# A change to a kernel

A Trainium2 kernel in raw Bass. Each change is traced through the code before it is run; then its result is given, and at the end why.

## The inputs

The reference program's inputs, by name, type and shape:

~~~text
x: float32 [4096, 512]
adj: float32 [4096, 4096]
L0_gnn_W: float32 [512, 512]
L0_gnn_b: float32 [512]
L0_gnn_src_proj: float32 [1, 8, 64]
L0_gnn_trg_proj: float32 [1, 8, 64]
L1_gnn_Wks: float32 [8, 512, 64]
L1_gnn_Wqs: float32 [8, 512, 64]
L1_gnn_Wvs: float32 [8, 512, 64]
L1_gnn_Wo: float32 [8, 64, 512]
~~~

## The kernel

This version passes the check below. Parts that the changes do not touch are left out, as marked.

~~~python
import math
from contextlib import ExitStack
import concourse.bass as bass
from concourse import mybir
F32 = mybir.dt.float32
F16 = mybir.dt.float16
BF16 = mybir.dt.bfloat16
ALU = mybir.AluOpType
ACT = mybir.ActivationFunctionType
AX = mybir.AxisListType
P = 128
N = 4096
F = 512
H = 8
D = 64
HP = H // 2
NT = N // P
KC = F // P
QB = 512
NB = N // QB
SUB = QB // P
# ... lines 22 to 26 left out
QK_SCALE = 256.0
W_SCALE = 256.0
H_SCALE = 16.0
TERMS = ((0, 0), (0, 1), (1, 0))
C_ROW = 4096.0
CREDIT = 2 * HP * NT
T_FLOOR = -70.0
VK = 2 * D + 2
VL = D + 2
MASK_FLOOR = -32768.0 * QK_SCALE * QK_SCALE * D ** 0.5
def layer0_project(nc, T, DR):
    CW = N // 2
    CH = N // CW
    CHUNKS = SUB * CH
# ... lines 41 to 43 left out
        def sb(name, shape, dt=F32):
            return ctx.enter_context(nc.sbuf_tensor(name, shape, dt))
        def pb(name, shape, dt=F32):
            return ctx.enter_context(nc.psum_tensor(name, shape, dt))
        def sem(name):
            return ctx.enter_context(nc.semaphore("a_" + name))
# ... lines 50 to 68 left out
        eps = sb("a_eps", [P, 1])
# ... lines 70 to 74 left out
        tp = [pb(f"a_tp{i}", [P, QB]) for i in range(2)]
# ... lines 76 to 84 left out
        s_x = [sem(f"x_in{i}") for i in range(2)]
        s_rank = sem("chunk_ranked")
# ... lines 87 to 93 left out
        s_eps = sem("eps")
# ... lines 95 to 326 left out
                            mm = nc.tensor.transpose(tq[:, u, :], st[:, u * P:(u + 1) * P], T["identf"][0:2 * H, 0:2 * H])
# ... lines 328 to 330 left out
def layer0_attention(nc, T, DR):
    PAIR = 2
# ... lines 333 to 339 left out
    BANKS = HP + 1
    COPY_STEP, STORE_LOAD = 1, 13
    CW = N // 4
    CHUNKS = SUB * N // CW
    ROW_RING = 2
    RANK_STEPS = [3 + 3 * ci // 2 for ci in range(CHUNKS)]
# ... lines 346 to 352 stand in the diff
    FIN_LAG = 2
# ... lines 354 to 357 left out
    with ExitStack() as ctx:
        def sb(name, shape, dt=F32):
            return ctx.enter_context(nc.sbuf_tensor(name, shape, dt))
        def pb(name, shape, dt=F32):
            return ctx.enter_context(nc.psum_tensor(name, shape, dt))
        def sem(name):
            return ctx.enter_context(nc.semaphore("b_" + name))
# ... lines 365 to 381 left out
        nlim = sb("b_nlim", [P, 2, SUB])
# ... lines 383 to 396 left out
        s_G = sem("max_of_r_and_u")
# ... lines 398 to 405 left out
        s_x = sem("x_in")
        s_lim = sem("limits_negated")
        s_srow = [sem(f"mask_piece_in{i}") for i in range(2)]
        s_ms = sem("row_masks")
# ... lines 410 to 418 left out
        s_rank = sem("chunk_ranked")
# ... lines 420 to 450 left out
            def load_diagonals(nb):
                for s in range(SUB):
                    at = bass.ds(nb * QB + s * P, P)
                    sp.dma_start(dg[:, s, :], DR["adjT"][at, at]).then_inc(s_dg, 16)
# ... lines 455 to 566 left out
        def _(act):
# ... lines 568 to 608 left out
            def mask_row(nb, par, j):
# ... lines 610 to 615 left out
                s = j // (N // SW)
                nc.scalar.activation(mrow[:, n % 2, :], srow[:, n % 2, :], ACT.Identity, bias=nlim[:, par, s:s + 1],
                                     scale=MASK_SCALE).then_inc(s_ms, 1)
            def copy_acc(nb, b):
                if b == 0:
                    act.wait_ge(s_used, nb * NT + NT)
                    act.wait_ge(s_turn, nb * BANKS + BANKS)
                nc.scalar.activation(oT[:, b, :], banks[b][:, :], ACT.Copy).then_inc(s_copy, 1)
# ... lines 624 to 632 stand in the diff
                        for ahead in range(SIGN_AHEAD):
# ... lines 634 to 636 left out
                    mask_row(nb, par, m)
                    if m == DIAG_SIGN:
                        act.wait_ge(s_diag, nb * 3 + 2)
# ... lines 640 to 645 stand in the diff
            for b in range(BANKS):
                copy_acc(NB - 1, b)
        @block.vector
        def _(dve):
            nc.vector.memset(den[:, :], 0.0).then_inc(s_set, 1)
            dve.sem_inc(s_o, 1)
            nc.vector.tensor_scalar(nu[:, :, :], T["u"][:, :, HV:H], -1.0, None, ALU.mult).then_inc(s_set, 1)
            def finish(nb, b):
                dve.wait_ge(s_turn, nb * BANKS + (b + 1 + BANKS))
# ... lines 655 to 661 left out
                nc.vector.tensor_tensor(o[:, hp % 2, :, :].rearrange("p s (x d) -> p s x d", x=2),
                                        turned[:, :].rearrange("p (s x d) -> p s x d", s=SUB, x=2),
                                        rden[:, :, hp, :].unsqueeze(3).to_broadcast([P, SUB, 2, D]), ALU.mult).then_inc(s_o, 1)
            def rank_chunk(nb, ci):
                s, c = divmod(ci, N // CW)
                dve.wait_ge(s_row[ci % ROW_RING], nb * (16 * CHUNKS // ROW_RING) + 16 * (ci // ROW_RING + 1))
                nc.vector.reduce_max(part[:, s, c:c + 1], rows[:, ci % ROW_RING, :], AX.X).then_inc(s_rank, 1)
# ... lines 669 to 682 stand in the diff
                        dve.wait_ge(s_R[par], half * (16 * H) + 16 * H)
# ... lines 684 to 686 left out
                    for h in range(HV):
                        nc.vector.scalar_tensor_tensor(out=PT[:, m % P_STEPS, h, :], in0=R[:, par, h, :],
                                                       scalar=T["u"][:, m, h:h + 1], in1=A[m % A_RING][:, :],
                                                       op0=ALU.max, op1=ALU.mult).then_inc(s_P, 1)
# ... lines 691 to 698 stand in the diff
                                                ALU.max).then_inc(s_diag, 1)
# ... lines 700 to 702 left out
            for b in range(BANKS):
# ... lines 704 to 715 left out
                    mm = nc.tensor.transpose(turned[:, s * P:(s + 1) * P], oT[:, (b - 1) % BANKS, s * P:(s + 1) * P], T["identf"][:, :])
# ... lines 717 to 743 left out
def layer1_project(nc, T, DR):
    RING = 4
    UNSCALE = QK_SCALE / (W_SCALE * H_SCALE)
    PAIRS = 2 * HP
    with ExitStack() as ctx:
        def sb(name, shape, dt=F32):
            return ctx.enter_context(nc.sbuf_tensor(name, shape, dt))
        def pb(name, shape, dt=F32):
# ... lines 752 to 757 stand in the diff
        W = [sb(f"c_w{x}", [P, KC, F]) for x in "qkv"]
        WS = [sb(f"c_w{x}S", [P, 2, KC, F], F16) for x in "qkv"]
# ... lines 760 to 764 left out
        eps = sb("c_eps", [P, 1])
        hi = sb("c_hi", [P, RING, QB], F16)
        lo = sb("c_lo", [P, RING, QB], F16)
        vt = sb("c_vt", [P, SUB, H, VK], F16)
        tp = [pb(f"c_tp{i}", [P, QB]) for i in range(KC)]
        qp = [pb(f"c_qp{i}", [P, QB]) for i in range(2)]
        vp = [pb(f"c_vp{i}", [P, F]) for i in range(2)]
# ... lines 772 to 778 stand in the diff
        s_wh = sem("weights_high")
# ... lines 780 to 784 left out
        s_hi = sem("hi")
# ... lines 786 to 792 stand in the diff
        block = ctx.enter_context(nc.Block())
        @block.sync
# ... lines 795 to 800 stand in the diff
            for g in range(NB):
                for j in range(PAIRS):
                    sp.wait_ge(s_lo, g * PAIRS + (j + 1))
# ... lines 804 to 813 stand in the diff
        def in_blocks(eng, body):
# ... lines 815 to 817 left out
        def _(pool):
            def load_x(g, s):
                pool.dma_start(xg[:, s, :], DR["x1"][g * QB + s * P:g * QB + (s + 1) * P, :]).then_inc(s_x[s], 16)
# ... lines 821 to 829 stand in the diff
                    load_x(g, s)
        @block.vector
        def _(dve):
            def bn(g, s):
                dve.wait_ge(s_x[s], g * 16 + 16)
# ... lines 835 to 839 left out
            def norm(g):
# ... lines 841 to 843 left out
                nc.vector.scalar_tensor_tensor(out=nmr[:, :], in0=mv[:, :, 0], scalar=-1.0, in1=rstd[:, :],
                                               op0=ALU.mult, op1=ALU.mult).then_inc(s_chain, 1)
            def low_weights(i):
# ... lines 847 to 852 stand in the diff
            low_weights(0)
            norm(0)
            def body(g, last):
                for c in range(KC):
                    dve.wait_ge(s_hTh, g * KC + (c + 1))
                    nc.vector.scalar_tensor_tensor(out=hT[:, 1, c, :], in0=tp[c][:, :], scalar=H_SCALE, in1=hT[:, 0, c, :],
                                                   op0=ALU.mult, op1=ALU.subtract).then_inc(s_hT, 1)
                if g == 0:
                    low_weights(1)
                for j in range(PAIRS):
                    if g == 0 and j == 2:
                        low_weights(2)
# ... lines 865 to 870 stand in the diff
                        aggregate(g + 1)
                    if not last and j == SUB + 1:
                        norm(g + 1)
                for s in range(SUB):
                    dve.wait_ge(s_vh, g * SUB + (s + 1))
# ... lines 876 to 882 stand in the diff
                act.wait_ge(s_mv, g * SUB + SUB)
                nc.scalar.activation(std[:, :], mv[:, :, 1], ACT.Sqrt, bias=eps[:, :]).then_inc(s_std, 1)
            def relu(g, s):
                if s == 0:
                    act.wait_ge(s_chain, (g + 1) * (SUB + 2))
                nc.scalar.activation(h[:, s, :], xg[:, s, :], ACT.Relu, bias=nmr[:, s:s + 1],
                                     scale=rstd[:, s:s + 1]).then_inc(s_h, 1)
# ... lines 890 to 897 left out
            def body(g, last):
                for c in range(KC):
                    act.wait_ge(s_tp, g * KC + (c + 1))
                    nc.scalar.activation(hT[:, 0, c, :], tp[c][:, :], ACT.Copy, scale=H_SCALE).then_inc(s_hTh, 1)
                if g == 0:
                    high_weights(1)
                for j in range(PAIRS):
                    if g == 0 and j == 2:
                        high_weights(2)
                    act.wait_ge(s_qout[j % RING], g * (32 * PAIRS // RING) + 32 * (j // RING + 1))
                    act.wait_ge(s_qp, g * PAIRS + (j + 1))
                    nc.scalar.activation(hi[:, j % RING, :], qp[j % 2][:, :], ACT.Copy, scale=UNSCALE).then_inc(s_hi, 1)
# ... lines 910 to 916 stand in the diff
                    nc.scalar.activation(vt[:, s, :, 0:D], vp[s % 2][:, :].rearrange("p (h k) -> p h k", h=H), ACT.Copy,
                                         scale=UNSCALE).then_inc(s_vh, 1)
                    if not last:
                        relu(g + 1, s)
            in_blocks(act, body)
# ... lines 922 to 932 stand in the diff
                    mm.then_inc(s_tp, 1)
                pe.wait_ge(s_hT, g * KC + 2 * KC)
                for j in range(PAIRS):
# ... lines 936 to 940 left out
                    for c in range(KC):
                        for a, b in TERMS:
# ... lines 943 to 948 stand in the diff
                    pe.wait_ge(s_v, g * SUB + (s + 1))
# ... lines 950 to 952 left out
                                                  start=(c == 0 and a == b == 0), stop=(c == KC - 1 and a == 1))
# ... lines 954 to 959 stand in the diff
    STEPS = HP * NT
    LAG = 2
    BANKS = 3
    F_RING, H_RING = 4, 8
    H_STEPS = H_RING // 2
    GROUPS = 4
    PER = NT // GROUPS
    MC = N // QB
    GUARDS = 2 * SUB * MC
    M1_USES = HP + SUB
    MASK_OPS = 2 + SUB
# ... lines 971 to 976 left out
    COPY_STEP, NORM_STEP, TURN_STEP, BACK_STEP, WO_STEP, STORE_STEP = LAG, 3, 5, 7, 11, 28
# ... lines 978 to 984 left out
        first = sum(guard_count(k) for k in range(mb))
        return range(first, first + guard_count(mb))
    assert sum(guard_count(mb) for mb in range(NT)) == GUARDS
    ROW_FREE = [(HP - 2) * NT + next(m for m in range(NT) if 2 * MC * (s + 1) - 1 in guards_of(m)) + 1 for s in range(SUB)]
# ... lines 989 to 993 left out
    def masked_by_vector(t):
# ... lines 995 to 1000 stand in the diff
        return sum(by_pool(k) == by_pool(t) for k in range(t + 1))
    with ExitStack() as ctx:
        def sb(name, shape, dt=F32):
            return ctx.enter_context(nc.sbuf_tensor(name, shape, dt))
        def pb(name, shape, dt=F32):
# ... lines 1006 to 1020 stand in the diff
        oN = sb("d_oN", [P, 2, HP, QB], F16)
        woS = sb("d_woS", [P, 2, HP, F], F16)
        xr = sb("d_xr", [P, SUB, F])
# ... lines 1024 to 1031 stand in the diff
        only = sb("d_only", [P, 2])
        idh = sb("d_idh", [P, P], F16)
        idm = sb("d_idm", [P, P], BF16)
        sc = [pb(f"d_sc{i}", [P, QB]) for i in range(BANKS)]
        gd = [pb(f"d_gd{i}", [P, QB]) for i in range(2)]
# ... lines 1037 to 1052 stand in the diff
        s_low = sem("low_by_vector")
        s_lowp = sem("low_by_gpsimd")
        s_used = sem("steps_used")
        s_G = sem("guard_scores")
        s_gm = sem("guard_max")
        s_cm = sem("row_max")
# ... lines 1059 to 1065 left out
        s_x = sem("const_and_x1_in")
        s_out = sem("out_stored")
        block = ctx.enter_context(nc.Block())
        def load_ka(sp, par, hp, i):
            cols = slice(i * PER * P, (i + 1) * PER * P)
            for x in range(2):
                row = (2 * hp + x) * D
                sp.dma_start(KA[0:D, par, x, cols], DR["kh"][row:row + D, cols]).then_inc(s_KA[par][i], 16)
                sp.dma_start(KA[D:P, par, x, cols], DR["kl"][row:row + D, cols]).then_inc(s_KA[par][i], 16)
        def load_q(sp, hp, nb):
            for x in range(2):
                row = (2 * hp + x) * D
                for half in range(2):
                    sp.dma_start(QA[half * D:(half + 1) * D, hp, x, :], DR["qh"][row:row + D, bass.ds(nb * QB, QB)]).then_inc(s_Q[hp], 16)
                sp.dma_start(QL[0:D, hp, x, :], DR["ql"][row:row + D, bass.ds(nb * QB, QB)]).then_inc(s_Q[hp], 16)
        def load_kb(sp, hp, i):
            cols = slice(i * PER * P, (i + 1) * PER * P)
            for x in range(2):
                row = (2 * hp + x) * D
# ... lines 1085 to 1089 left out
        def load_diagonals(sp, nb):
            for s in range(SUB):
                rows = bass.ds(nb * QB + s * P, P)
                sp.dma_start(dblk[:, s, :], DR["adj"][rows, bass.ds(nb * QB + s * P, P)]).then_inc(s_dblk, 16)
        def load_mr(sp, nb, s):
            sp.dma_start(MR[:, s, :], DR["mr"][bass.ds(nb * QB + s * P, P), :]).then_inc(s_MR[s], 16)
        def load_mt(sp, nb, i):
            cols = slice(i * PER * QB, (i + 1) * PER * QB)
            sp.dma_start(MT[:, i * PER:(i + 1) * PER, :].rearrange("p m n -> p (m n)"),
# ... lines 1099 to 1119 stand in the diff
                sp.wait_ge(s_out, nb * 16 + 16)
            def body(nb, first):
                for hp in range(HP):
                    nxt = (hp + 1) % HP
                    for mb in range(NT):
                        step = hp * NT + mb
                        if mb == Q_STEP:
                            sp.wait_ge(s_S, nb * TILES + (hp * PAIR + CREDIT))
                            load_q(sp, (hp + 2) % HP, nb if hp < HP - 2 else (nb + 1) % NB)
# ... lines 1129 to 1146 left out
                        for s in range(SUB):
                            if step == ROW_FREE[s]:
                                sp.wait_ge(s_gm, (nb * HP + HP - 1) * GUARDS + 2 * MC * (s + 1))
                                load_mr(sp, (nb + 1) % NB, s)
                        if step == STORE_STEP:
# ... lines 1152 to 1155 left out
                            sp.dma_start(xr[:, :, :], DR["x1"][bass.ds(nb * QB, QB), :].rearrange("(s p) f -> p s f", p=P)).then_inc(s_x, 16)
            for nb in range(NB):
                body(nb, nb == 0)
# ... lines 1159 to 1165 stand in the diff
                sp.wait_ge(s_KB[i], 32 * (HP * NB + 1))
                sp.wait_ge(s_V[i], 16 * (HP * NB + (1 if i < GROUPS - 1 else 0)))
                sp.wait_ge(s_MT[i], 16 * (NB + (1 if i < GROUPS - 1 else 0)))
            for s in range(SUB):
                sp.wait_ge(s_MR[s], 16 * (NB + 1))
        def split(eng, engine, nb, t):
            engine.wait_ge(s_P, nb * TILES + (CREDIT + t + 1))
            eng.tensor_tensor(PL[:, t % H_RING, :], PF[:, t % F_RING, :], PH[:, t % H_RING, :],
# ... lines 1174 to 1183 stand in the diff
                for t in range(TILES):
                    if by_pool(t):
# ... lines 1186 to 1192 stand in the diff
            act.sem_inc(s_ac, 1)
            def copy_acc(nb, hp):
                act.wait_ge(s_used, nb * STEPS + ((hp + 1) * NT + H_STEPS))
                act.wait_ge(s_oN, 2 * (nb * HP + hp) + 1)
                nc.scalar.activation(oC[:, 0, :, :].rearrange("p s k -> p (s k)"), acc[0][:, 0:SUB * K], ACT.Copy).then_inc(s_ac, 1)
            def body(nb, first):
                for hp in range(HP):
                    for mb in range(NT):
                        if mb == COPY_STEP:
# ... lines 1202 to 1220 left out
        def _(dve):
            nc.vector.tensor_copy(only[D:D + 2, :], T["identf"][D:D + 2, D:D + 2]).then_inc(s_set, 1)
            nc.vector.tensor_scalar(idm[:, :], T["identf"][:, :], -MASK_FLOOR, None, ALU.mult).then_inc(s_set, 1)
# ... lines 1224 to 1228 left out
            def mask_setup(run, nb):
                nc.vector.tensor_scalar(brow[:, :], T["amax"][:, bass.ds(nb * SUB, SUB)], 1.0, None,
                                        ALU.max).then_inc(s_mk, 1)
                dve.wait_ge(s_dblk, run * (16 * SUB) + 16 * SUB)
                nc.vector.tensor_tensor(dblk[:, :, :], dblk[:, :, :], T["identf"][:, :].unsqueeze(1).to_broadcast([P, SUB, P]),
                                        ALU.max).then_inc(s_mk, 1)
            def mask_diagonal(run, nb, s):
                if s == 0:
                    dve.wait_ge(s_mk, run * MASK_OPS + 2)
                dve.wait_ge(s_MR[s], run * 16 + 16)
                nc.vector.tensor_scalar(MR[:, s, bass.ds(nb * QB + s * P, P)], dblk[:, s, :], brow[:, s:s + 1], MASK_FLOOR,
                                        ALU.is_lt, ALU.mult).then_inc(s_mk, 1)
            def guard(it, gi, mask_count=None):
                s, x, c = gi // (2 * MC), gi // MC % 2, gi % MC
                if mask_count is not None:
                    dve.wait_ge(s_mk, mask_count)
                if gi >= 2 or not isinstance(it, int):
                    dve.wait_ge(s_gm, it * GUARDS + (gi - 1))
                dve.wait_ge(s_G, it * GUARDS + (gi + 1))
                nc.vector.tensor_tensor_reduce(out=junk[:, gi % 2, :], in0=gd[gi % 2][:, :], in1=MR[:, s, c * QB:(c + 1) * QB],
# ... lines 1249 to 1258 stand in the diff
                    nc.vector.tensor_scalar(QL[D:D + 2, hp, x, :], gd[0][D:D + 2, :], shift[D:D + 2, :], only[D:D + 2, x:x + 1],
                                            ALU.add, ALU.mult).then_inc(s_crowc, 1)
            def copy_acc(nb, hp):
                dve.wait_ge(s_used, nb * STEPS + ((hp + 1) * NT + H_STEPS))
                nc.vector.tensor_copy(oC[:, 1, :, :].rearrange("p s k -> p (s k)"), acc[1][:, 0:SUB * K]).then_inc(s_acv, 1)
            def normalise(nb, hp):
# ... lines 1265 to 1268 left out
                nc.vector.tensor_tensor(oR[:, :, :].rearrange("p s (x d) -> p x s d", x=2), oC[:, :, :, 0:D],
                                        rd[:, :, :, :].to_broadcast([P, 2, SUB, D]), ALU.mult).then_inc(s_oN, 1)
            def copy_turned(nb, hp):
                dve.wait_ge(s_m1w, nb * M1_USES + (hp + 2))
                nc.vector.tensor_scalar(oN[:, 0, hp, :], misc1[:, :], O_SCALE, None, ALU.mult).then_inc(s_oNh, 1)
                dve.wait_ge(s_oNh, nb * HP + (hp + 1))
                nc.vector.scalar_tensor_tensor(out=oN[:, 1, hp, :], in0=misc1[:, :], scalar=O_SCALE, in1=oN[:, 0, hp, :],
# ... lines 1276 to 1282 stand in the diff
            def finish(nb, hp, mb):
                if mb == COPY_STEP:
                    copy_acc(nb, hp)
# ... lines 1286 to 1288 left out
                    copy_turned(nb, hp)
# ... lines 1290 to 1303 stand in the diff
            def body(nb, first):
                for hp in range(HP):
                    for mb in range(NT):
# ... lines 1307 to 1309 left out
                        elif not first:
# ... lines 1311 to 1343 left out
        def _(pe):
            pe.sem_inc(s_S, CREDIT)
            pe.sem_inc(s_used, H_STEPS)
            pe.sem_inc(s_m1w, 1)
            def guard(it, nxt, gi, count, blk):
                par = nxt % 2
                s, x, c = gi // (2 * MC), gi // MC % 2, gi % MC
# ... lines 1351 to 1357 stand in the diff
                                 start=True, stop=True).then_inc(s_G, 1)
            def crow(it):
                pe.wait_ge(s_cm, 2 * it + 2)
                for s in range(SUB):
                    mm = nc.tensor.matmul(gd[0][D:D + 2, s * P:(s + 1) * P], cmh[:, s, :], idh[:, :], start=True, stop=True,
                                          tile_position=(0, D))
                mm.then_inc(s_crow, 1)
            def scores(nb, hp, mb, x):
                par, t = hp % 2, hp * PAIR + 2 * mb + x
# ... lines 1367 to 1403 left out
                    mm = nc.tensor.transpose(misc1[:, s * P:(s + 1) * P], oR[:, s, :], T["identf"][:, :])
# ... lines 1405 to 1414 left out
            def finish(nb, hp, mb):
                if mb == TURN_STEP:
                    turn(nb, hp)
# ... lines 1418 to 1428 stand in the diff
                    for mb in range(NT):
                        step = hp * NT + mb
                        if mb == 0:
# ... lines 1432 to 1438 stand in the diff
                            if hp == 0:
                                pe.wait_ge(s_MT[mb // PER], nb * 16 + 16)
                        guards = list(guards_of(mb))
                        it, nxt, count = nb * HP + (hp + 1), (hp + 1) % HP, nb * 2 + (hp + 1) // 2
                        blk = nb if hp < HP - 1 else nb + 1
                        scores(nb, hp, mb, 0)
                        for gi in guards[:1]:
                            guard(it, nxt, gi, count, blk)
# ... lines 1447 to 1467 left out
def build(nc, DR):
    with ExitStack() as ctx:
        def sb(name, shape, dt=F32):
            return ctx.enter_context(nc.sbuf_tensor(name, shape, dt))
        T = {
            "identf": sb("identf", [P, P]),
            "amax": sb("amax", [P, NT]),
        }
        with ExitStack() as layer0:
            def sb0(name, shape, dt=F32):
                return layer0.enter_context(nc.sbuf_tensor(name, shape, dt))
            T["V"] = sb0("V0", [P, NT, H, D + 2])
# ... lines 1480 to 1483 left out
            T["s_am"] = layer0.enter_context(nc.semaphore("am_in0"))
            T["s_R"] = layer0.enter_context(nc.semaphore("r_in0"))
# ... lines 1486 to 1491 stand in the diff
            ("qh", (F, N), F16), ("ql", (F, N), F16), ("kh", (F, N), F16), ("kl", (F, N), F16)]
# ... lines 1493 to 1511 left out
    DR = {k[3:]: nc.dram_tensor(k, v.shape, mybir.dt.from_np(v.dtype), kind="ExternalInput").ap() for k, v in arrays.items()}
# ... lines 1513 to 1516 left out
~~~

## The check

Each version is built for the chip and then run in the instruction-level simulator with its race detector on. The run must end, and the outputs must be finite and agree with the reference within bounds. A version can fail by a data race, a semaphore race, a deadlock, NaN or inf, wrong values, a read of memory that it has not written, or a refusal by the build. The simulator fills memory that was never written with NaN and refuses most reads of bytes that still belong to an earlier tile. The race detector takes semaphore waits and drains, with what follows from them, as order. Queue order serves between TensorE's matmuls and transposes, except in the row-tile case below; on another engine it does not order a compute instruction's write after an earlier compute instruction's read, whatever the distance. It also counts as data races, when nothing orders them, two engines on one PSUM bank and 32-partition quadrant, reads included; two matmuls from different row tiles of one tiling mode into one bank and quadrant; and two Pool instructions in which different Q7 cores both read or both write the same 16 partitions, the cores being counted from each operand's start partition. A wait on an engine's compute instruction covers its earlier compute instructions. Most reads of SBUF or PSUM bytes last written under another tensor's name are refused, padding included.

## Change 1, to the kernel above

~~~diff
--- before.py
+++ after.py
@@ -346,7 +346,6 @@
     ROW_LOADS = [4 + 3 * ci // 4 for ci in range(CHUNKS)]
     AMAX_LOAD = 15
     SW = N // 8
-    LIMIT_STEP = NT - 3
     PIECES = SUB * N // SW
     MASK_SCALE = 2.0 ** 58
     TURN_STEPS = (3, 5, 7, 9, 11)
@@ -624,9 +623,6 @@
             def body(nb, half, par, first, last):
                 for m in range(NT):
                     exp_adj(nb, m, first)
-                    if m == COPY_STEP and not first:
-                        for b in range(BANKS):
-                            copy_acc(nb - 1, b)
                     move_rows(nb * PIECES + m)
                     max_lifted(nb, half, par, m)
                     if m == 0:
@@ -640,6 +636,9 @@
                         if not first:
                             act.wait_ge(s_md, nb * (16 * SUB))
                         nc.scalar.activation(MD[:, :, :], dg[:, :, :], ACT.Sign).then_inc(s_diag, 1)
+                    if m == COPY_STEP and not first:
+                        for b in range(BANKS):
+                            copy_acc(nb - 1, b)
             load_row(0)
             each_block(act, body)
             store_row(NB * PIECES - 1)
@@ -669,14 +668,6 @@
                 if ci == CHUNKS - 1:
                     dve.wait_ge(s_rank, nb * (CHUNKS + 1) + CHUNKS)
                     nc.vector.reduce_max(T["amax"][:, bass.ds(nb * SUB + SUB, SUB)], part[:, :, :], AX.X).then_inc(s_rank, 1)
-            def limits(nb):
-                if nb:
-                    dve.wait_ge(s_rank, nb * (CHUNKS + 1))
-                if nb >= 2:
-                    dve.wait_ge(s_ms, (nb - 1) * PIECES)
-                nc.vector.tensor_scalar(nlim[:, nb % 2, :], T["amax"][:, nb * SUB:(nb + 1) * SUB], 1.0, -MASK_SCALE,
-                                        ALU.max, ALU.mult).then_inc(s_lim, 1)
-            limits(0)
             def body(nb, half, par, first, last):
                 for m in range(NT):
                     if m == 0:
@@ -691,8 +682,12 @@
                     for ci in range(CHUNKS):
                         if not last and m == RANK_STEPS[ci]:
                             rank_chunk(nb, ci)
-                    if m == LIMIT_STEP and not last:
-                        limits(nb + 1)
+                    if m == 0:
+                        if nb:
+                            dve.wait_ge(s_rank, nb * (CHUNKS + 1))
+                            dve.wait_ge(s_ms, nb * PIECES - PIECES)
+                        nc.vector.tensor_scalar(nlim[:, par, :], T["amax"][:, nb * SUB:(nb + 1) * SUB], 1.0, -MASK_SCALE,
+                                                ALU.max, ALU.mult).then_inc(s_lim, 1)
                     if m == DIAG_MAX:
                         dve.wait_ge(s_dg, nb * (16 * SUB) + 16 * SUB)
                         nc.vector.tensor_tensor(dg[:, :, :], dg[:, :, :], T["identf"][:, :].unsqueeze(1).to_broadcast([P, SUB, P]),
@@ -752,6 +747,11 @@
             return ctx.enter_context(nc.psum_tensor(name, shape, dt))
         def sem(name):
             return ctx.enter_context(nc.semaphore("c_" + name))
+        KA, QA, QL, KB, MR, dblk, brow, gm, junk = (T[name] for name in ("KA", "QA", "QL", "KB", "MR", "dblk", "brow", "gm", "junk"))
+        s_KA, s_Q, s_MR, s_dblk, s_mk, s_fill = (T[name] for name in ("s_KA", "s_Q", "s_MR", "s_dblk", "s_mk", "s_fill"))
+        MC = N // QB
+        PER_CHUNK = 2 * SUB
+        FIRST_GUARDS = {0: (0, 1), 1: (2, 3), 4: (4, 5), 5: (6, 7)}
         xg = sb("c_xg", [P, SUB, F])
         h = sb("c_h", [P, SUB, F])
         hT = sb("c_hT", [P, 2, KC, QB], F16)
@@ -772,7 +772,9 @@
         s_w = [sem(f"w_in{x}") for x in "qkv"]
         s_x = [sem(f"x_in{s}") for s in range(SUB)]
         s_chain = sem("vector_chain")
-        s_eps = sem("eps")
+        s_eps = sem("eps_and_v_constant_column")
+        s_G = sem("first_guard_scores")
+        s_gm = sem("first_guard_max")
         s_mv = sem("variance")
         s_std = sem("std")
         s_h = sem("h")
@@ -786,7 +788,6 @@
         s_lo = sem("lo")
         s_qout = [sem(f"qk_stored{i}") for i in range(RING)]
         s_vp = sem("v_psum")
-        s_vset = sem("v_constant_column")
         s_vh = sem("v_high")
         s_v = sem("v_split")
         s_vout = sem("v_stored")
@@ -795,6 +796,27 @@
         def _(sp):
             for i, name in enumerate(("Wq", "Wk", "Wv")):
                 sp.dma_start(W[i][:, :, :], DR[name].rearrange("(c p) n -> p c n", p=P)).then_inc(s_w[i], 16)
+            def load_first_rows():
+                for s in range(SUB):
+                    sp.dma_start(dblk[:, s, :], DR["adj"][s * P:(s + 1) * P, s * P:(s + 1) * P]).then_inc(s_dblk, 16)
+                for s in range(SUB):
+                    sp.dma_start(MR[:, s, :], DR["mr"][s * P:(s + 1) * P, :]).then_inc(s_MR[s], 16)
+            def load_first_queries():
+                for hp in range(2):
+                    sp.wait_ge(s_qout[hp], 32 * 2)
+                    for x in range(2):
+                        row = (2 * hp + x) * D
+                        for half in range(2):
+                            sp.dma_start(QA[half * D:(half + 1) * D, hp, x, :], DR["qh"][row:row + D, 0:QB]).then_inc(s_Q[hp], 16)
+                        sp.dma_start(QL[0:D, hp, x, :], DR["ql"][row:row + D, 0:QB]).then_inc(s_Q[hp], 16)
+            def load_first_keys(c):
+                sp.wait_ge(s_qout[0], 32 * (2 * c + 3))
+                if c % 2:
+                    sp.wait_ge(s_KA[0][c // 2], 64)
+                cols = slice(c * QB, (c + 1) * QB)
+                for x in range(2):
+                    sp.dma_start(KA[0:D, 0, x, cols], DR["kh"][x * D:(x + 1) * D, cols]).then_inc(s_KA[0][c // 2], 16)
+                    sp.dma_start(KA[D:P, 0, x, cols], DR["kl"][x * D:(x + 1) * D, cols]).then_inc(s_KA[0][c // 2], 16)
             for i in range(RING):
                 sp.sem_inc(s_qout[i], 32)
             sp.sem_inc(s_vout, 16 * SUB)
@@ -804,10 +826,18 @@
                     row, i, to = (j % HP) * P, j % RING, "qk"[j // HP]
                     for half, tile in (("h", hi), ("l", lo)):
                         sp.dma_start(DR[to + half][row:row + P, bass.ds(g * QB, QB)], tile[:, i, :]).then_inc(s_qout[i], 16)
+                if g == 0:
+                    load_first_rows()
+                if g == NB - 1:
+                    load_first_keys(g)
                 for s in range(SUB):
                     sp.wait_ge(s_v, g * SUB + (s + 3))
                     sp.dma_start(DR["v1"][:, bass.ds(g * QB + s * P, P), :].rearrange("h p k -> p h k"),
                                  vt[:, s, :, :].rearrange("p (h a) k -> p h (a k)", a=2)).then_inc(s_vout, 16)
+                if g == 0:
+                    load_first_queries()
+                if g < NB - 1:
+                    load_first_keys(g)
             for i in range(RING):
                 sp.wait_ge(s_qout[i], 32 * (NB * PAIRS // RING + 1))
             sp.wait_ge(s_vout, 16 * SUB * (NB + 1))
@@ -821,9 +851,14 @@
             for s in range(SUB):
                 load_x(0, s)
             pool.memset(eps[:, :], EPS).then_inc(s_eps, 1)
-            pool.memset(vt[:, :, :, :], 0.0).then_inc(s_vset, 1)
-            pool.wait_ge(s_vset, 1)
-            pool.memset(vt[:, :, :, D:D + 1], QK_SCALE).then_inc(s_vset, 1)
+            pool.memset(vt[:, :, :, :], 0.0).then_inc(s_eps, 1)
+            pool.wait_ge(s_eps, 2)
+            pool.memset(vt[:, :, :, D:D + 1], QK_SCALE).then_inc(s_eps, 1)
+            pool.wait_ge(s_eps, 3)
+            pool.memset(QL[D:P, :, :, :], 0.0).then_inc(s_fill, 1)
+            pool.memset(KB[D:P, :, :], 0.0).then_inc(s_fill, 1)
+            pool.wait_ge(s_fill, 2)
+            pool.memset(KB[D:D + 2, :, :], C_ROW).then_inc(s_fill, 1)
             for g in range(1, NB):
                 for s in range(SUB):
                     pool.wait_ge(s_h, (g - 1) * SUB + (s + 1))
@@ -847,6 +882,26 @@
                 dve.wait_ge(s_wh, i + 1)
                 nc.vector.scalar_tensor_tensor(out=WS[i][:, 1, :, :], in0=W[i][:, :, :], scalar=W_SCALE, in1=WS[i][:, 0, :, :],
                                                op0=ALU.mult, op1=ALU.subtract).then_inc(s_ws, 1)
+            def first_mask_rows():
+                nc.vector.tensor_scalar(brow[:, :], T["amax"][:, 0:SUB], 1.0, None, ALU.max).then_inc(s_mk, 1)
+                dve.wait_ge(s_dblk, 16 * SUB)
+                nc.vector.tensor_tensor(dblk[:, :, :], dblk[:, :, :], T["identf"][:, :].unsqueeze(1).to_broadcast([P, SUB, P]),
+                                        ALU.max).then_inc(s_mk, 1)
+                dve.wait_ge(s_mk, 2)
+                for s in range(SUB):
+                    dve.wait_ge(s_MR[s], 16)
+                    nc.vector.tensor_scalar(MR[:, s, s * P:(s + 1) * P], dblk[:, s, :], brow[:, s:s + 1], MASK_FLOOR,
+                                            ALU.is_lt, ALU.mult).then_inc(s_mk, 1)
+            def first_guard(c, k):
+                s, x = k // 2, k % 2
+                if c == 0 and k == 0:
+                    dve.wait_ge(s_mk, 2 + SUB)
+                if c * PER_CHUNK + k >= 2:
+                    dve.wait_ge(s_gm, c * PER_CHUNK + k - 1)
+                dve.wait_ge(s_G, c * PER_CHUNK + k + 1)
+                nc.vector.tensor_tensor_reduce(out=junk[:, k % 2, :], in0=tp[k % KC][:, :], in1=MR[:, s, c * QB:(c + 1) * QB],
+                                               scale=1.0, scalar=-3.0e38, op0=ALU.add, op1=ALU.max,
+                                               accum_out=gm[:, x, s, c:c + 1]).then_inc(s_gm, 1)
             for s in range(SUB):
                 bn(0, s)
             aggregate(0)
@@ -865,6 +920,9 @@
                     dve.wait_ge(s_hi, g * PAIRS + (j + 1))
                     nc.vector.scalar_tensor_tensor(out=lo[:, j % RING, :], in0=qp[j % 2][:, :], scalar=UNSCALE,
                                                    in1=hi[:, j % RING, :], op0=ALU.mult, op1=ALU.subtract).then_inc(s_lo, 1)
+                    if g and j - 1 in FIRST_GUARDS:
+                        for k in FIRST_GUARDS[j - 1]:
+                            first_guard(g - 1, k)
                     if not last and j < SUB:
                         bn(g + 1, j)
                     if not last and j == SUB:
@@ -876,7 +934,11 @@
                     nc.vector.scalar_tensor_tensor(out=vt[:, s, :, VL:VK], in0=vp[s % 2][:, :].rearrange("p (h k) -> p h k", h=H),
                                                    scalar=UNSCALE, in1=vt[:, s, :, 0:D], op0=ALU.mult,
                                                    op1=ALU.subtract).then_inc(s_v, 1)
+                if g == 0:
+                    first_mask_rows()
             in_blocks(dve, body)
+            for k in range(PER_CHUNK):
+                first_guard(NB - 1, k)
         @block.scalar
         def _(act):
             def root(g):
@@ -910,7 +972,7 @@
                     if not last and j == SUB:
                         root(g + 1)
                 if g == 0:
-                    act.wait_ge(s_vset, 2)
+                    act.wait_ge(s_eps, 3)
                 act.wait_ge(s_vout, g * (16 * SUB) + 16 * SUB)
                 for s in range(SUB):
                     act.wait_ge(s_vp, g * SUB + (s + 1))
@@ -922,11 +984,25 @@
         @block.tensor
         def _(pe):
             pe.sem_inc(s_hT, KC)
+            def first_guard(c, k):
+                s, x = k // 2, k % 2
+                if k == 0:
+                    pe.wait_ge(s_KA[0][c // 2], 64 * (c % 2 + 1))
+                if c == 0 and k == 0:
+                    pe.wait_ge(s_Q[0], 96)
+                if k >= KC:
+                    pe.wait_ge(s_gm, c * PER_CHUNK + k - KC + 1)
+                elif c == NB - 1:
+                    pe.wait_ge(s_gm, (c - 1) * PER_CHUNK + KC + k + 1)
+                nc.tensor.matmul(tp[k % KC][:, :], QA[:, 0, x, s * P:(s + 1) * P], KA[:, 0, x, c * QB:(c + 1) * QB],
+                                 start=True, stop=True).then_inc(s_G, 1)
             pe.sem_inc(s_v, 2)
             def body(g, last):
                 pe.wait_ge(s_h, g * SUB + SUB)
                 for c in range(KC):
                     pe.wait_ge(s_hT, g * KC + (c + 1))
+                    if g >= 2:
+                        pe.wait_ge(s_gm, (g - 2) * PER_CHUNK + KC + c + 1)
                     for s in range(SUB):
                         mm = nc.tensor.transpose(tp[c][:, s * P:(s + 1) * P], h[:, s, c * P:(c + 1) * P],
                                                  T["identf"][:, :])
@@ -943,6 +1019,9 @@
                             mm = nc.tensor.matmul(qp[j % 2][:, :], w[:, a, c, col:col + P], hT[:, b, c, :],
                                                   start=(c == 0 and a == b == 0), stop=(c == KC - 1 and a == 1))
                     mm.then_inc(s_qp, 1)
+                    if g and j in FIRST_GUARDS:
+                        for k in FIRST_GUARDS[j]:
+                            first_guard(g - 1, k)
                 if g == 0:
                     pe.wait_ge(s_ws, 3)
                 for s in range(SUB):
@@ -954,6 +1033,8 @@
                     mm.then_inc(s_vp, 1)
                 pe.wait_ge(s_lo, g * PAIRS + PAIRS)
             in_blocks(pe, body)
+            for k in range(PER_CHUNK):
+                first_guard(NB - 1, k)
 def layer1_attention(nc, T, DR):
     TILES = 2 * HP * NT
     PAIR = 2 * NT
@@ -995,6 +1076,8 @@
         return t % 2 == 1 if t < PAIR else t % 8 in (3, 5, 7)
     def vector_masks(t):
         return sum(masked_by_vector(k) for k in range(t + 1))
+    def keys_landed(par, count):
+        return 64 * (count + (2 if par == 0 else 1))
     def by_pool(t):
         return t % F_RING in POOL_SLOTS
     def split_count(t):
@@ -1006,15 +1089,10 @@
             return ctx.enter_context(nc.psum_tensor(name, shape, dt))
         def sem(name):
             return ctx.enter_context(nc.semaphore("d_" + name))
-        KA = sb("d_KA", [P, 2, 2, N], F16)
-        KB = sb("d_KB", [P, 2, N], F16)
+        KA, QA, QL, KB, MR, dblk, brow, gm, junk = (T[name] for name in ("KA", "QA", "QL", "KB", "MR", "dblk", "brow", "gm", "junk"))
+        s_KA, s_Q, s_MR, s_dblk, s_mk, s_fill = (T[name] for name in ("s_KA", "s_Q", "s_MR", "s_dblk", "s_mk", "s_fill"))
         V = sb("d_V", [P, NT, 2, VK], F16)
-        QA = sb("d_QA", [P, HP, 2, QB], F16)
-        QL = sb("d_QL", [P, HP, 2, QB], F16)
-        MR = sb("d_MR", [P, SUB, N], BF16)
         MT = sb("d_MT", [P, NT, QB], BF16)
-        dblk = sb("d_dblk", [P, SUB, P])
-        brow = sb("d_brow", [P, SUB])
         PF = sb("d_PF", [P, F_RING, QB])
         PH = sb("d_PH", [P, H_RING, QB], F16)
         PL = sb("d_PL", [P, H_RING, QB], F16)
@@ -1024,8 +1102,6 @@
         oC = sb("d_oC", [P, 2, SUB, K])
         rd = sb("d_rd", [P, 2, SUB, 1])
         oR = sb("d_oR", [P, SUB, P])
-        junk = sb("d_junk", [P, 2, QB], BF16)
-        gm = sb("d_gm", [P, 2, SUB, MC])
         cm = sb("d_cm", [P, 2, SUB])
         cmh = sb("d_cmh", [P, SUB, 2], F16)
         shift = sb("d_shift", [P, 1])
@@ -1037,16 +1113,10 @@
         acc = [pb(f"d_acc{i}", [P, QB]) for i in range(2)]
         misc1 = pb("d_misc1", [P, QB])
         s_set = sem("constants_set")
-        s_fill = sem("rows_filled")
         s_oNh = sem("normalised_high")
-        s_KA = [[sem(f"ka_in{par}{i}") for i in range(GROUPS)] for par in range(2)]
-        s_Q = [sem(f"q_in{i}") for i in range(HP)]
         s_KB = [sem(f"kb_in{i}") for i in range(GROUPS)]
         s_V = [sem(f"v_in{i}") for i in range(GROUPS)]
         s_MT = [sem(f"mask_in{i}") for i in range(GROUPS)]
-        s_MR = [sem(f"mask_rows_in{s}") for s in range(SUB)]
-        s_dblk = sem("adj_diagonal_in")
-        s_mk = sem("mask_made")
         s_S = sem("scores")
         s_M = sem("scores_masked_by_vector")
         s_P = sem("exp_done")
@@ -1099,21 +1169,13 @@
                          DR["mt"][bass.ds(nb * P, P), cols]).then_inc(s_MT[i], 16)
         @block.sync
         def _(sp):
-            sp.dma_start(idh[:, :], DR["idh"]).then_inc(s_x, 16)
-            sp.dma_start(xr[:, :, :], DR["Wo"].rearrange("(c p) n -> p c n", p=P)).then_inc(s_x, 16)
-            load_diagonals(sp, 0)
-            for s in range(SUB):
-                load_mr(sp, 0, s)
-            for hp in range(2):
-                load_q(sp, hp, 0)
-            for i in range(GROUPS):
-                load_ka(sp, 0, 0, i)
-            for i in range(GROUPS):
-                load_ka(sp, 1, 1, i)
+            sp.dma_start(idh[:, :], DR["idh"]).then_inc(s_fill, 16)
             for i in range(GROUPS):
                 load_kb(sp, 0, i)
                 load_mt(sp, 0, i)
                 load_v(sp, 0, i)
+                load_ka(sp, 1, 1, i)
+            sp.dma_start(xr[:, :, :], DR["Wo"].rearrange("(c p) n -> p c n", p=P)).then_inc(s_x, 16)
             def store(nb):
                 sp.wait_ge(s_m1, nb * M1_USES + (M1_USES + 1))
                 sp.dma_start(DR["out"][bass.ds(nb * QB, QB), :].rearrange("(s p) f -> p s f", p=P), xr[:, :, :]).then_inc(s_out, 16)
@@ -1159,7 +1221,7 @@
             store(NB - 1)
             for par in range(2):
                 for i in range(GROUPS):
-                    sp.wait_ge(s_KA[par][i], 64 * (2 * NB + 1))
+                    sp.wait_ge(s_KA[par][i], keys_landed(par, 2 * NB))
             for hp in range(HP):
                 sp.wait_ge(s_Q[hp], 96 * (NB + (1 if hp < 2 else 0)))
             for i in range(GROUPS):
@@ -1174,10 +1236,6 @@
                               ALU.subtract).then_inc(s_lowp if by_pool(t) else s_low, 1)
         @block.gpsimd
         def _(pool):
-            pool.memset(QL[D:P, :, :, :], 0.0).then_inc(s_fill, 1)
-            pool.memset(KB[D:P, :, :], 0.0).then_inc(s_fill, 1)
-            pool.wait_ge(s_fill, 2)
-            pool.memset(KB[D:D + 2, :, :], C_ROW).then_inc(s_fill, 1)
             pool.memset(shift[D:D + 2, :], P_SHIFT / C_ROW).then_inc(s_fill, 1)
             pool.sem_inc(s_lowp, PER_RING[1])
             for nb in range(NB):
@@ -1186,7 +1244,7 @@
                         split(nc.gpsimd, pool, nb, t)
         @block.scalar
         def _(act):
-            act.wait_ge(s_x, 16 * 2)
+            act.wait_ge(s_x, 16)
             act.wait_ge(s_set, 2)
             nc.scalar.activation(woS[:, 0, :, :], xr[:, :, :], ACT.Copy, scale=W_SCALE).then_inc(s_set, 1)
             act.sem_inc(s_P, CREDIT)
@@ -1249,10 +1307,12 @@
                                                scale=1.0, scalar=-3.0e38, op0=ALU.add, op1=ALU.max,
                                                accum_out=gm[:, x, s, c:c + 1]).then_inc(s_gm, 1)
                 if gi == GUARDS - 1:
-                    dve.wait_ge(s_gm, it * GUARDS + (gi + 1))
-                    nc.vector.reduce_max(cm[:, :, :], gm[:, :, :, :], AX.X).then_inc(s_cm, 1)
-                    dve.wait_ge(s_cm, 2 * it + 1)
-                    nc.vector.tensor_scalar(cmh[:, :, :].rearrange("p s x -> p x s"), cm[:, :, :], -1.0 / C_ROW, None, ALU.mult).then_inc(s_cm, 1)
+                    merge_guards(it)
+            def merge_guards(it):
+                dve.wait_ge(s_gm, it * GUARDS + GUARDS)
+                nc.vector.reduce_max(cm[:, :, :], gm[:, :, :, :], AX.X).then_inc(s_cm, 1)
+                dve.wait_ge(s_cm, 2 * it + 1)
+                nc.vector.tensor_scalar(cmh[:, :, :].rearrange("p s x -> p x s"), cm[:, :, :], -1.0 / C_ROW, None, ALU.mult).then_inc(s_cm, 1)
             def copy_crows(it, hp):
                 dve.wait_ge(s_crow, it + 1)
                 for x in range(2):
@@ -1276,7 +1336,7 @@
                                                op0=ALU.mult, op1=ALU.subtract).then_inc(s_m1, 1)
             def add_rows(nb, s):
                 if s == 0:
-                    dve.wait_ge(s_x, nb * 16 + 48)
+                    dve.wait_ge(s_x, nb * 16 + 32)
                 dve.wait_ge(s_m1w, nb * M1_USES + (HP + s + 2))
                 nc.vector.scalar_tensor_tensor(out=xr[:, s, :], in0=misc1[:, :], scalar=1.0 / (O_SCALE * W_SCALE),
                                                in1=xr[:, s, :], op0=ALU.mult, op1=ALU.add).then_inc(s_m1, 1)
@@ -1290,14 +1350,11 @@
                 s = (mb - WO_STEP - 2) // 3
                 if hp == HP - 1 and (mb - WO_STEP - 2) % 3 == 0 and 0 <= s < SUB:
                     add_rows(nb, s)
-            mask_setup(0, 0)
-            for s in range(SUB):
-                mask_diagonal(0, 0, s)
-            for gi in range(GUARDS):
-                guard(0, gi, 2 + gi // (2 * MC) + 1 if gi % (2 * MC) == 0 else None)
-            dve.wait_ge(s_fill, 4)
+            dve.sem_inc(s_gm, GUARDS)
+            merge_guards(0)
+            dve.wait_ge(s_fill, 4 + 16)
             copy_crows(0, 0)
-            dve.wait_ge(s_x, 16 * 2)
+            dve.wait_ge(s_x, 16)
             dve.wait_ge(s_set, 3)
             nc.vector.scalar_tensor_tensor(out=woS[:, 1, :, :], in0=xr[:, :, :], scalar=W_SCALE, in1=woS[:, 0, :, :],
                                            op0=ALU.mult, op1=ALU.subtract).then_inc(s_set, 1)
@@ -1351,7 +1408,7 @@
                 if gi == 0:
                     pe.wait_ge(s_Q[nxt], blk * 96 + 96)
                 if s == 0 and x == 0 and c % (MC // GROUPS) == 0:
-                    pe.wait_ge(s_KA[par][c // (MC // GROUPS)], count * 64 + 64)
+                    pe.wait_ge(s_KA[par][c // (MC // GROUPS)], keys_landed(par, count))
                 if gi >= 2 or not isinstance(it, int):
                     pe.wait_ge(s_gm, it * GUARDS + (gi - 1))
                 nc.tensor.matmul(gd[gi % 2][:, :], QA[:, nxt, x, s * P:(s + 1) * P], KA[:, par, x, c * QB:(c + 1) * QB],
@@ -1418,11 +1475,9 @@
                 s = (mb - WO_STEP) // 3
                 if hp == HP - 1 and (mb - WO_STEP) % 3 == 0 and 0 <= s < SUB:
                     project_out(nb, s)
-            for gi in range(GUARDS):
-                guard(0, 0, gi, 0, 0)
-            pe.wait_ge(s_x, 16 * 2)
+            pe.sem_inc(s_G, GUARDS)
+            pe.wait_ge(s_fill, 4 + 16)
             crow(0)
-            pe.wait_ge(s_fill, 4)
             pe.wait_ge(s_set, 2)
             def body(nb, first):
                 for hp in range(HP):
@@ -1432,7 +1487,7 @@
                             count = nb * 2 + hp // 2
                             pe.wait_ge(s_Q[hp], nb * 96 + 96)
                             for i in range(GROUPS):
-                                pe.wait_ge(s_KA[hp % 2][i], count * 64 + 64)
+                                pe.wait_ge(s_KA[hp % 2][i], keys_landed(hp % 2, count))
                             pe.wait_ge(s_crowc, nb * (2 * HP) + (2 * hp + 2))
                         if mb % PER == 0:
                             pe.wait_ge(s_KB[mb // PER], nb * (32 * HP) + 32 * (hp + 1))
@@ -1486,6 +1541,16 @@
             T["s_stage"] = [layer0.enter_context(nc.semaphore(f"adjT_in{i}")) for i in range(3)]
             layer0_project(nc, T, DR)
             layer0_attention(nc, T, DR)
+        for name, shape, dt in (("KA", [P, 2, 2, N], F16), ("KB", [P, 2, N], F16), ("QA", [P, HP, 2, QB], F16), ("QL", [P, HP, 2, QB], F16),
+                                ("MR", [P, SUB, N], BF16), ("dblk", [P, SUB, P], F32), ("brow", [P, SUB], F32),
+                                ("gm", [P, 2, SUB, N // QB], F32), ("junk", [P, 2, QB], BF16)):
+            T[name] = sb("d_" + name, shape, dt)
+        T["s_KA"] = [[ctx.enter_context(nc.semaphore(f"d_ka_in{par}{i}")) for i in range(4)] for par in range(2)]
+        T["s_Q"] = [ctx.enter_context(nc.semaphore(f"d_q_in{i}")) for i in range(HP)]
+        T["s_MR"] = [ctx.enter_context(nc.semaphore(f"d_mask_rows_in{s}")) for s in range(SUB)]
+        T["s_dblk"] = ctx.enter_context(nc.semaphore("d_adj_diagonal_in"))
+        T["s_mk"] = ctx.enter_context(nc.semaphore("d_mask_made"))
+        T["s_fill"] = ctx.enter_context(nc.semaphore("d_rows_filled"))
         layer1_project(nc, T, DR)
         layer1_attention(nc, T, DR)
 _SCRATCH = [("amax", (N,), F32), ("r", (H, N), F32), ("x1", (N, F), F32), ("mt", (NB * P, NT * QB), BF16), ("mr", (N, N), BF16), ("v1", (HP, N, 2 * VK), F16),
~~~

### Trace

1. Hunks in order.
- Layer 0 attention: `LIMIT_STEP` is removed, and Scalar's `copy_acc` moves behind `mask_row` and the diagonal sign. Vector's `limits` becomes inline code at `m == 0`.
- Layer 1 projection: it takes KA, QA, QL, KB, MR, dblk, brow, gm, junk and their semaphores from `T`. It adds `s_G` and `s_gm`, and merges `s_vset` into `s_eps`.
- SP gains first loads of rows, queries and keys; Pool gains the QL/KB memsets; Vector and PE gain mask rows and 64 first guards in banks `tp`.
- Layer 1 attention: allocations and initial loads go, `keys_landed` appears, `idh` counts on `s_fill`, `s_x` thresholds drop by 16, `merge_guards` is split out, and `s_gm` and `s_G` are credited with GUARDS.
- `build`: the shared tensors and semaphores are allocated after layer 0 closes.

2. Could the late limit deadlock layer 0? At block nb, Vector writes `nlim[:, par]` after its step 0 products. `half*(16*H)+16*H` on `s_R[par]` fits par = nb % 2. Scalar's visible calls before `mask_row(nb, par, 0)` are exp, moves and max for step 0. Vector's step 0 needs A[0] and PT slot 0, last used by block nb-1. PE can finish block nb-1 without anything from nb. No cycle shows; the bodies of `max_lifted` and `exp_adj` and the value of DIAG_SIGN are left out.

3. Is nlim overwritten too early? PIECES = 4*4096/512 = 32. For nb = 2 the wait is `s_ms >= 32`, all masks of block 0, the last readers of that half. For nb = 1 it is 0, and the half is unused. The amax read is covered by `s_rank >= nb*17`, and CHUNKS + 1 = 17. Values are as before.

4. The moved copy: PE's first write of block nb needs it. Scalar reaches it at m = 1 after two mask rows, which need `s_lim` nb+1, loaded pieces and the stores of earlier pieces. `s_used` for nb-1 comes from old work, so no printed line waits in a circle.

5. Space during projection, per partition. Shared: KA 32768, KB 16384, QA 8192, QL 8192, MR 32768, dblk 2048, brow 16, gm 256, junk 2048 = 102672. Projection: W 24576, WS 24576, xg, h, hT 8192 each, hi and lo 4096 each, vt 8320 = 90240. With identf and amax the sum is 193552 bytes against about 212992; the rest is small statistics. PSUM: 4 + 2 + 2 = 8 banks, unchanged.

6. Queries: does `s_qout[hp] >= 64` prove the j = hp stores, when j = hp+4 adds to the same semaphore? The start is 32 and j = hp adds 32. Scalar waits `32*(j // RING + 1)` = 64 before writing hi for j = hp+4, and SP issues that store only after the following `s_lo`. So 64 was reached before any later increment existed.

7. Keys: pair 0 of K is j = 4, slot 0. After block c the count is 32 + 64(c+1) = 32*(2c+3), exactly the waited value: 96, 352 for c = 4, 544 for c = 7. SP has not issued block c+1. Four DMAs give 64 per chunk and two chunks share a group. The odd chunk waits for 64 first, so PE's 64 and 128 are unambiguous. QA and QL take 6*16 = 96 for `s_Q[0]`.

8. Does PE overwrite a live `tp` bank? For k < 4 in body g, `s_hT >= g*4+8` has covered Vector's reads, each behind Scalar's `s_hTh`. For k >= 4 the wait `c*8+k-3` means guard k-4 was read. Transposes at g = 2 wait 5 to 8, the reads of guards 4 to 7 of chunk 0; at g = 7 they wait 45 to 48. The tail at c = 7, k = 0 waits 53, guard 4 of chunk 6. No two engines are on one of these banks unordered.

9. Deadlock in projection? PE issues guards 0,1 after j = 0; 2,3 after j = 1; 4,5 after j = 4; 6,7 after j = 5. Vector reads them after lo 1, 2, 5, 6. PE at k = 4,5 needs counts c*8+1 and +2, given at Vector's j = 1, whose scores are out. At k = 6,7 it needs +3 and +4, given at j = 2. PE's chunk g-1 keys need SP to finish block g-1, whose last v wait is (g-1)*4+6, reached by Vector's four splits plus the credit of 2. No return edge exists.

10. Mask rows: `s_mk` goes 1, 2, then four more to 6 = 2 + SUB, and MASK_OPS is 6, so run 1 keeps its base. Vector waits for `s_dblk` 64 and each `s_MR` 16. brow and dblk are ordered by `s_mk >= 2`, MR writes by `s_mk >= 6`. The junk pair is reused behind `s_gm` n-1. The accumulators cover 8 chunks * 4 s * 2 x, so every gm byte is written, under the same tensor.

11. Pool: `vt` memsets start at partition 0 and QL at 64, so different cores serve partitions 64 to 79; `pool.wait_ge(s_eps, 3)` orders them. QL, KB and the KB pair all start at 64, and `s_fill >= 2` orders the rewrite. The DMA writes QL[0:D], other partitions. Scalar's `s_eps >= 3` covers both vt memsets.

12. Attention start: could `s_fill >= 20` be met by a mixture? Three come from projection, one from `shift`, 16 from `idh`: 20 is the whole sum, so all are needed. The Trainium skill's DMA rules ask for a dedicated semaphore that is 0 at first DMA use, and here it is 3. Yet the stated mechanism, a +1 per engine with the remainder posted, depends on no start value, and the full sum is what is waited. Passing code credits `s_qout` with 32 before its DMAs.

13. Other counts. `keys_landed(0, n)` = 64(n+2) fits two deliveries; par 1 gives 64(n+1) from the one load. The final 1152 and 1088 fit 16 reloads each. `s_x`: Wo gives 16, then x1 gives 32 = nb*16+32. Credits of 64 on `s_gm` and `s_G` match it = 1. `merge_guards(0)` waits 64 and reads gm behind the Block end; cm becomes 2, crow runs, then `s_crowc` >= 2 holds PE's next gd[0] write. The reduce is complete by `s_cm >= 1` before gm is rewritten.

14. Removed waits: Vector's and PE's for the initial guards go with their work; `idh` keeps a wait before `crow(0)`, now on `s_fill`. KA reload waits are left out; the credits keep their absolute counts unchanged.

15. Weighing: no printed line yields a fault. The riskiest new access is the reuse of `tp` by guards and transposes, closed by `pe.wait_ge(s_gm, (g - 2) * PER_CHUNK + KC + c + 1)`. Remaining doubt lies in the mixed `s_fill` and the unseen layer 0 helpers around the moved copy. The forecast is that the version passes.

Verdict before the run: it passes the check (chance of passing: 77 in 100).

### Result

The version passed the check.

## Why change 1 passed

A near version failed with a data race:

~~~text
RaceCondition: Serialization hazard (Pool instruction with Q7 core 4 writing SBUF partitions 64-79 then Pool instruction with Q7 core 0 writing SBUF partitions 64-79): the earlier instruction is Pool instruction #877 and engine Pool is only synchronized with Pool instructions through #876 when the current instruction issues; two Q7 cores both reading, or both writing, the same 16 SBUF partitions at the same time can corrupt data and hang the Pool engine (seen on trn2 hardware). Make the Pool engine wait for the earlier instruction's completion before it issues the current one.
Earlier instruction:
[cut]
~~~

From that version to this one:

~~~diff
--- before.py
+++ after.py
@@ -855,4 +855,5 @@
             pool.wait_ge(s_eps, 2)
             pool.memset(vt[:, :, :, D:D + 1], QK_SCALE).then_inc(s_eps, 1)
+            pool.wait_ge(s_eps, 3)
             pool.memset(QL[D:P, :, :, :], 0.0).then_inc(s_fill, 1)
             pool.memset(KB[D:P, :, :], 0.0).then_inc(s_fill, 1)
@@ -1169,5 +1170,5 @@
         @block.sync
         def _(sp):
-            sp.dma_start(idh[:, :], DR["idh"]).then_inc(s_x, 16)
+            sp.dma_start(idh[:, :], DR["idh"]).then_inc(s_fill, 16)
             for i in range(GROUPS):
                 load_kb(sp, 0, i)
@@ -1244,5 +1245,5 @@
         @block.scalar
         def _(act):
-            act.wait_ge(s_x, 16 * 2)
+            act.wait_ge(s_x, 16)
             act.wait_ge(s_set, 2)
             nc.scalar.activation(woS[:, 0, :, :], xr[:, :, :], ACT.Copy, scale=W_SCALE).then_inc(s_set, 1)
@@ -1336,5 +1337,5 @@
             def add_rows(nb, s):
                 if s == 0:
-                    dve.wait_ge(s_x, nb * 16 + 48)
+                    dve.wait_ge(s_x, nb * 16 + 32)
                 dve.wait_ge(s_m1w, nb * M1_USES + (HP + s + 2))
                 nc.vector.scalar_tensor_tensor(out=xr[:, s, :], in0=misc1[:, :], scalar=1.0 / (O_SCALE * W_SCALE),
@@ -1352,7 +1353,7 @@
             dve.sem_inc(s_gm, GUARDS)
             merge_guards(0)
-            dve.wait_ge(s_fill, 4)
+            dve.wait_ge(s_fill, 4 + 16)
             copy_crows(0, 0)
-            dve.wait_ge(s_x, 16 * 2)
+            dve.wait_ge(s_x, 16)
             dve.wait_ge(s_set, 3)
             nc.vector.scalar_tensor_tensor(out=woS[:, 1, :, :], in0=xr[:, :, :], scalar=W_SCALE, in1=woS[:, 0, :, :],
@@ -1476,7 +1477,6 @@
                     project_out(nb, s)
             pe.sem_inc(s_G, GUARDS)
-            pe.wait_ge(s_x, 16)
+            pe.wait_ge(s_fill, 4 + 16)
             crow(0)
-            pe.wait_ge(s_fill, 4)
             pe.wait_ge(s_set, 2)
             def body(nb, first):
~~~

The place most easily broken is on the Pool queue, where memsets of different start partitions now follow each other. `pool.memset(vt[:, :, :, D:D + 1], QK_SCALE)` starts at partition 0, so core 4 writes partitions 64-79. `pool.memset(QL[D:P, :, :, :], 0.0)` starts at D = 64, so core 0 writes 64-79. The tensors are different; the partitions are the same. `pool.wait_ge(s_eps, 3)` counts the eps memset and both vt memsets, so the QL memset issues only after they complete.

The near version lacks that line, and its message names exactly this pattern: core 4 writing 64-79, then core 0, with Pool synchronized only through #876 while the earlier instruction is #877. The cut message does not name the tensors, but the lines fix the pair. Of the memsets in front of QL that start at partition 0, only the vt column memset is not covered by `pool.wait_ge(s_eps, 2)`, and the first memset after it that starts at 64 is QL. The other differing lines move the count of `idh` from `s_x` to `s_fill`. In the near version `idh` and `Wo` both counted on `s_x`, so `pe.wait_ge(s_x, 16)` before `crow(0)` did not by itself prove that `idh` had landed; the message does not report this. The deciding rule, that two cores may not both write the same 16 partitions unordered, comes from the message. The Trainium skill's GPSIMD page supports the missing barrier: consecutive Pool instructions do not synchronise the cores.

In the earlier passing kernel the two memsets stood in different phases: vt in `layer1_project`, QL in `layer1_attention`, each under its own `nc.Block()`. QL to KB needs no wait, as both start at 64.

The trace in hindsight. The forecast was right. Step 11 decided it: it saw that vt starts at partition 0 and QL at 64, and closed the pair with `pool.wait_ge(s_eps, 3)`. The recount gives 193552 bytes in step 5, 96, 352 and 544 in step 7, 53 in step 8, 20 in step 12, and 1152 and 1088 in step 13. Steps 2, 4 and 14 rested partly on left-out lines, and so did the 16 reloads in step 13. The pass settles the doubts of step 15 for the checker: the moved `copy_acc` and the mixed `s_fill` raised no fault. Behaviour on a chip is not run.

To carry over. When memsets are moved next to others on the Pool queue, compare operand start partitions even across different tensors. Where they map different Q7 cores to the same 16 partitions, check for a wait on the earlier memset's completion before the later one.
